# A change to a kernel

A Trainium2 kernel in raw Bass. Each change is traced through the code before it is run; then its result is given, and at the end why.

## The inputs

From the reference program:

~~~python
kernel_name = 'mk_decoder_preln_d2_seqx_r8_962f89'
~~~

The reference program's inputs, by name, type and shape:

~~~text
x: float32 [16, 64, 128]
ctx_1024: float32 [16, 64, 128]
mask_Bx1x1xS2_fk0: float32 [16, 1, 1, 64]
L0_attn_Wq: float32 [128, 128]
L0_attn_Wk: float32 [32, 128]
L0_attn_Wv: float32 [32, 128]
L0_attn_Wp: float32 [128, 128]
L0_attn_q_gain: float32 [16]
L0_xattn_Wq: float32 [128, 128]
L0_xattn_bq: float32 [128]
L0_xattn_Wk: float32 [128, 128]
L0_xattn_bk: float32 [128]
L0_xattn_Wv: float32 [128, 128]
L0_xattn_bv: float32 [128]
L0_xattn_Wo: float32 [128, 128]
L0_xattn_bo: float32 [128]
L0_ffn_gate_w: float32 [128, 8]
L0_ffn_w1: float32 [8, 128, 512]
L0_ffn_w2: float32 [8, 512, 128]
L0_ffn_w3: float32 [8, 128, 512]
L1_attn_Wqk_w: float32 [256, 128]
L1_attn_Wqk_b: float32 [256]
L1_attn_Wv_w: float32 [128, 128]
L1_attn_Wv_b: float32 [128]
L1_attn_Wn_w: float32 [16, 128]
L1_attn_Wn_b: float32 [16]
L1_attn_Wo_w: float32 [128, 128]
L1_attn_Wo_b: float32 [128]
L1_ffn_w1: float32 [128, 512]
L1_ffn_b1: float32 [512]
L1_ffn_w2: float32 [512, 128]
L1_ffn_b2: float32 [128]
~~~

## The kernel

This version passes the check below. Parts that the changes do not touch are left out, as marked.

~~~python
from contextlib import ExitStack
import numpy as np
import concourse.bass as bass
from concourse import mybir
F32 = mybir.dt.float32
BF16 = mybir.dt.bfloat16
ALU = mybir.AluOpType
ACT = mybir.ActivationFunctionType
X = mybir.AxisListType.X
P = 128
D = 128
BATCH, SEQ = 16, 64
NT = BATCH * SEQ // P
NQ = NT // 2
H, HD, NG, NR = 16, 8, 4, 4
E, F, FC = 8, 512, 4
SCALE = float(1.0 / np.sqrt(np.float32(HD)))
MASKED = -1.0e30
MAGIC = 1.5 * 2.0 ** 23
LN_EPS = 1e-5
RMS_EPS = float(np.finfo(np.float32).eps)
AUG = HD + 1
OW = H * AUG
FIX = 256.0
JITTER = 0.01
NB = 4
JOBS = [(j[0], int(j[1])) for j in (
    "A0 A1 A2 B0 B1 A3 B2 B3 A4 A5 B4 B5 D0 D1 A6 A7 B6 D2 B7 D3 D4 D5 D6 D7").split()]
URGENCY = {}
AHEAD = 3
LATENCY = 0.17
WARM = 0.22
def stages():
    st = {}
    def add(name, i, engine, cost, after, bank=None, emptied_by=()):
        st[name, i] = (engine, cost, [a for a in after if a and a[1] >= 0], bank, emptied_by)
    where = {j: n for n, j in enumerate(JOBS)}
    a_jobs = [n for n, (L, _) in enumerate(JOBS) if L == "A"]
    for n, (L, t) in enumerate(JOBS):
        def before(name):
            return name, n - 2
        A, masked = L == "A", L != "D"
        x_from = {"A": None, "B": ("update", where["A", t]), "D": ("addback", t // 2)}[L]
        if n >= AHEAD:
            add("stats", n, "vector", 0.6, [x_from])
        add("rstd", n, "pool", 0.5, [("stats", n)])
        add("front", n, "vector", 2.0 if A else 0.3, [("rstd", n), before("xT")])
        add("xT", n, "tensor", 0.1, [("front", n), before("proj")], "Mp", [("xTin", n)])
        add("xTin", n, "scalar", 0.2, [("xT", n), before("proj")])
        add("proj", n, "tensor", 0.1 if A else 0.7, [("xTin", n), L == "B" and ("textin", t // 2)], "Mp",
            [("qkvout" if A else "add", n)])
        if A:
            add("qkvout", n, "scalar", 0.4, [("proj", n), n >= 2 and ("rotB", a_jobs[max(a_jobs.index(n) - 2, 0)])])
            if a_jobs.index(n) < 2:
                add("qkvout", n, "scalar", 0.4, [("proj", n)])
            add("rotA", n, "vector", 1.1, [("qkvout", n)])
            add("rms", n, "pool", 3.6, [("rotA", n)])
            add("rotB", n, "vector", 2.4, [("rms", n), before("turn")])
        else:
            add("add", n, "vector", 0.5, [("proj", n), before("turn"), n >= 2 and JOBS[n - 2][0] != "A" and before("pad")])
            add("bias", n, "pool", 0.4, [("front", n), ("params", 0)])
            add("pad", n, "scalar", 1.0, [("add", n), before("turn"), ("params", 0)])
        add("turn", n, "tensor", 0.9 if A else 1.9, [("rotB" if A else "pad", n), before("scores")], "Sp", [("take", n)])
        add("take", n, "scalar", 0.9 if A else 1.6, [("turn", n), before("scores"), before("values")])
        add("scores", n, "tensor", 2.1 if A else 1.8, [("take", n)], "Sp", [("shift", n)])
        add("shift", n, "vector", 2.4 if masked else 1.1, [("scores", n), masked and before("exps"), before("tp1"), before("values")])
        if masked:
            add("exps", n, "scalar", 0.9, [("shift", n)])
            add("tp0", n, "tensor", 0.4, [("exps", n)], "Tp", [("tpin0", n)])
            add("tp1", n, "tensor", 0.4, [("tp0", n)], "Tp", [("tpin1", n)])
            add("tpin0", n, "scalar", 0.5, [("tp0", n), before("values")])
            add("tpin1", n, "scalar", 0.5, [("tp1", n), ("tpin0", n)])
        add("values", n, "tensor", 1.7, [("tpin1" if masked else "shift", n), ("take", n), before("yT")], "Op", [("norm", n)])
        add("norm", n, "vector", {"A": 2.7, "B": 0.9, "D": 0.5}[L], [("values", n), before("yT")])
        add("yT", n, "tensor", 0.1, [("norm", n), before("out")], "Op", [("yTin", n)])
        add("yTin", n, "scalar", 0.2, [("yT", n), before("out")])
        add("out", n, "tensor", 0.2, [("yTin", n)], "Op", [("update", n)])
        add("update", n, "vector", 0.4, [("out", n), ("bias", n)])
    add("params", 0, "vector", 0.3, [("front", where["A", 1])])
    add("tnorm", 0, "pool", 1.6, [("tsum", 0)])
    add("tnorm2", 0, "vector", 0.6, [("tnorm", 0)])
    for i in range(NQ):
        add("text", i, "tensor", 0.2, [], "Mp", [("textin", i)])
        add("textin", i, "scalar", 0.3, [("text", i)])
        add("tn", i, "vector", 0.4, [("tnorm2", 0), ("tnT", i - 1)])
        add("tnT", i, "tensor", 0.2, [("tn", i)], "Mp", [("tnin", i)])
        add("tnin", i, "scalar", 0.3, [("tnT", i)])
    for q in range(NQ):
        reused = ("weigh", E * (q - 1) - 1)
        add("pstats", q, "vector", 0.9, [("update", where["B", 2 * q + i]) for i in range(2)])
        add("prstd", q, "pool", 0.6, [("pstats", q)])
        add("pnorm", q, "vector", 0.5, [("prstd", q), reused, ("pT", q - 2)])
        add("pT", q, "tensor", 0.2, [("pnorm", q)], "Tp", [("pTin", q)])
        add("pTin", q, "scalar", 0.3, [("pT", q), q >= 2 and ("gu", E * FC * (q - 1) - 1)])
        add("logits", q, "tensor", 0.1, [("pTin", q)], "Mp", [("lgcopy", q)])
        add("lgcopy", q, "vector", 0.1, [("logits", q), ("routeB", q - 1)])
        add("routeA", q, "vector", 4.0, [("lgcopy", q)])
        add("zexp", q, "scalar", 0.2, [("routeA", q)])
        add("routeB", q, "vector", 1.2, [("zexp", q), reused])
        add("oT", q, "scalar", 0.3, [("down", E * FC * (q + 1) - 1), ("back", q - 1)])
        add("back", q, "tensor", 0.2, [("oT", q)], "Tp", [("addback", q)])
        add("addback", q, "vector", 0.3, [("back", q)])
    for k in range(NQ * E):
        add("weigh", k, "pool", 0.7, [("routeB", k // E), ("xwT", k - 2)])
        add("xwT", k, "tensor", 0.2, [("weigh", k)], "Tp", [("xwTin", k)])
        add("xwTin", k, "scalar", 0.3, [("xwT", k), k >= 2 and ("gu", FC * (k - 1) - 1)])
    for u in range(NQ * E * FC):
        q = u // (E * FC)
        add("gu", u, "tensor", 0.87, [("xwTin", u // FC), ("pTin", q)], f"FU{u % 2}", [("gate", u)])
        add("uo", u, "scalar", 0.53, [("gu", u), ("h", u - NB)])
        add("gate", u, "vector", 0.34, [("uo", u), ("down", u - NB)])
        add("h", u, "pool", 0.7, [("gate", u)])
        add("down", u, "tensor", 0.44, [("h", u), u % (E * FC) == 0 and ("oT", q - 1)])
    for p in range(NQ):
        add("gstats", p, "vector", 1.0, [("update", where["D", 2 * p + i]) for i in range(2)])
        add("gpow", p, "pool", 1.2, [("gstats", p)])
        add("gnorm", p, "vector", 1.3, [("gpow", p), ("zT", p - 1), ("tnT", NQ - 1)])
        add("gT", p, "tensor", 0.2, [("gnorm", p), ("zh1", p - 1)], "Tp", [("gTin", p)])
        add("gTin", p, "scalar", 0.3, [("gT", p), ("zh1", p - 1)])
        add("sim", p, "tensor", 0.4, [("gTin", p), ("tnin", NQ - 1)], "Mp", [("best", p)])
        add("best", p, "vector", 1.3, [("sim", p), ("pickT", p - 1)])
        add("pickT", p, "tensor", 0.2, [("best", p)], "Tp", [("pickin", p)])
        add("pickin", p, "scalar", 0.3, [("pickT", p), ("got", p - 1)])
        add("got", p, "tensor", 0.4, [("pickin", p)], "Op", [("gadd", p)])
        add("gadd", p, "vector", 1.3, [("got", p)])
        add("zpow", p, "pool", 0.6, [("gadd", p)])
        add("znorm", p, "vector", 0.5, [("zpow", p), ("gT", p)])
        add("zT", p, "tensor", 0.2, [("znorm", p)], "Tp", [("zTin", p)])
        add("zTin", p, "scalar", 0.3, [("zT", p), ("sim", p)])
        for k in range(2):
            add(f"zh{k}", p, "tensor", 0.9, [("zTin", p), k == 1 and ("zh0", p)], ("Tp", "Mp")[k], [(f"ha{k}", p)])
            add(f"ha{k}", p, "scalar", 0.5, [(f"zh{k}", p), (f"nodes{k}", p - 1), k == 1 and ("ha0", p)])
            add(f"nodes{k}", p, "vector", 2.0, [(f"ha{k}", p), (f"blend{k}", p - 1), k == 1 and ("nodes0", p)])
            add(f"blend{k}", p, "vector", (1.1, 3.1)[k], [(("mix", "gelu")[k], p), ("zout", p - 1)])
        add("mix", p, "pool", 4.2, [("gelu", p)])
        add("gelu", p, "scalar", 4.6, [("nodes0", p), ("nodes1", p), ("blend1", p - 1), ("blend0", p - 1)])
        add("zout", p, "tensor", 1.7, [("blend0", p), ("blend1", p)], "Mp", [("finish", p)])
        add("finish", p, "vector", 1.4, [("zout", p)])
    last = {}
    for n in range(1, len(JOBS)):
        if ("tp0", n) in st:
            done = max((m for m in range(n) if ("tp1", m) in st), default=-1)
            st["tp0", n][2].append(("tp1", done))
            st["tpin0", n][2].append(("tpin1", done))
    for name, i in sorted(st):
# ... lines 146 to 151 left out
def plan():
    st = stages()
    followers, path = {}, {}
    for s, (_, _, after, _, _) in st.items():
# ... lines 156 to 179 left out
    def ready_soon():
        return any(s[0] != "keep_warm" for e in engines for s in ready[e]) or any(ev[2] for ev in events)
    events = [(t, 1, ()) for t in free_at.values()]
    while events:
# ... lines 184 to 195 left out
        for e in engines:
            can = [s for s in ready[e] if not full.get(st[s][3])] if free_at[e] <= now else []
            if e == "tensor" and not can and free_at[e] <= now and ready_soon() and not 0 < units[0] < NQ * E * FC:
                order[e].append(("keep_warm", 0))
                free_at[e] = now + WARM
                events.append((free_at[e], 1, ()))
            if can:
# ... lines 203 to 205 left out
                if st[s][3]:
                    full[st[s][3]] = len(st[s][4])
                units[0] += s[0] == "gu"
                free_at[e] = now + st[s][1]
                events += [(free_at[e], 1, ()), (free_at[e] + LATENCY, 0, s)]
    assert sum(s in st for o in order.values() for s in o) == len(st)
    return order
def build(nc, d, out):
    ctx = ExitStack()
    with ctx:
        def sb(name, shape, dt=F32):
            return ctx.enter_context(nc.sbuf_tensor(name, shape, dt))
        def sem(name):
            return ctx.enter_context(nc.semaphore(name))
        def carve(tensor):
            at = [0]
            def take(*shape):
                n = int(np.prod(shape))
                ap = tensor[:, at[0]:at[0] + n]
                at[0] += n
                return ap.rearrange("p (a b) -> p a b", b=shape[1]) if len(shape) == 2 else ap
            return take
        x = sb("x", [P, NT, D])
        text = sb("text", [P, NT, D])
        textT = sb("textT", [P, NT, P])
        tnormT = sb("tnormT", [P, NT, P])
# ... lines 232 to 239 left out
        w_qkv, w_p, gain = param(192), param(D), param(20)
        params = sb("params", [P, d["params"].shape[1]])
        param = carve(params)
        w_in, w_out, b_in, b_out = {}, {}, {}, {}
        for L, n in (("B", 384), ("D", 400)):
# ... lines 245 to 266 left out
        text_sum = sb("text_sum", [P, NT])
        minus_half, half_ = sb("minus_half", [P, 20]), sb("half", [P, 20])
        small = sb("small", [P, 4])
        xn = sb("xn", [P, 2, D])
        xint = sb("xint", [P, 2, D], BF16)
        gam = sb("gam", [P, 4, 1])
        xnT = sb("xnT", [P, 2, P])
        xintT = sb("xintT", [P, 2, P], BF16)
        qkv = sb("qkv", [P, 2, 192])
        proj = sb("proj", [P, 2, 400])
        sq = sb("sq", [P, 2, 20, HD])
        rr, rk = sb("rr", [P, 2, 20]), sb("rk", [P, 20])
        rms = sb("rms", [P, 2, 2, 20])
        fac = sb("fac", [P, 2, 20])
        qn, m1, m2 = (sb(n, [P, 20, HD]) for n in ("qn", "m1", "m2"))
        gav = sb("gav", [P, 1])
        qpad = sb("qpad", [P, 2, NR, NG, 32])
        kpad = sb("kpad", [P, 2, NR, NG, 32])
        kpad_m = sb("kpad_m", [P, 2, NR, NG, 32])
        vtok = sb("vtok", [P, 2, NG * HD])
        qT = sb("qT", [P, 2, NR, P])
        kbd = sb("kbd", [P, 2, NR, 2, 64])
        vbd = sb("vbd", [P, 2, 8, 2, 2 * AUG])
        probs = sb("probs", [P, 2, H, 64])
        mx = sb("mx", [P, H])
        pT = sb("pT", [P, 2, 8, P])
        rden = sb("rden", [P, H])
        nexp = sb("nexp", [P, 2, H])
        y = sb("y", [P, 2, H, HD])
        yint = sb("yint", [P, 2, D], BF16)
        ygam = sb("ygam", [P, 2, 1])
        yT = sb("yT", [P, 2, P])
        yintT = sb("yintT", [P, 2, P], BF16)
        qt = sb("qt", [P, D])
        xall = sb("xall", [P, 2, 2, D])
        xallT = sb("xallT", [P, 2, 2, P])
        xw = sb("xw", [P, 2, 2, D])
        xwT = sb("xwT", [P, 2, 2, P])
        th = sb("th", [P, NB, 256])
        hh = sb("hh", [P, NB, 256])
        uu = sb("uu", [P, NB, 256])
        oT = sb("oT", [P, 2, P])
        base, hot, kept, zz = (sb(n, [P, 2, 2, E]) for n in ("base", "hot", "kept", "zz"))
        thr, zsum = sb("thr", [P, 2, 2]), sb("zsum", [P, 2, 2])
        first, tied, absl = sb("first", [P, 2]), sb("tied", [P, 2, E]), sb("absl", [P, 2, E])
        wt = sb("wt", [P, 2, 2, E])
        xz = sb("xz", [P, 2, D])
        xzT = sb("xzT", [P, 2, P])
        sim, sim2 = sb("sim", [P, 2, 64]), sb("sim2", [P, 2, 64])
        best = [sb(f"best{i}", [P, 2]) for i in range(2)]
        pick = sb("pick", [P, 2, P])
        pickT = sb("pickT", [P, 2, P])
        ha, hi_, hn, g0, g1 = (sb(n, [P, 2, 512]) for n in ("ha", "hi", "hn", "g0", "g1"))
        hd, fo = sb("hd", [P, 2, 512]), sb("fo", [P, 2 * D])
        hq = sb("hq", [P, FC, 256])
        b1x = sb("b1x", [P, FC])
        quarter = sb("quarter", [P, 1])
        Sp = ctx.enter_context(nc.psum_tensor("Sp", [P, 1024], F32))
        FU = ctx.enter_context(nc.psum_tensor("FU", [P, 2, 512], F32))
        Tp = ctx.enter_context(nc.psum_tensor("Tp", [P, 512], F32))
        Op = ctx.enter_context(nc.psum_tensor("Op", [P, 512], F32))
        Mp = ctx.enter_context(nc.psum_tensor("Mp", [P, 512], F32))
        AC = ctx.enter_context(nc.psum_tensor("AC", [P, 512], F32))
# ... lines 330 to 338 left out
        S = {n: sem("S_" + n) for n in (
            "var_ready rstd_ready xn_ready xT_mm xT_in proj_mm turn_mm act_took scores_mm shifted "
            "pT_mm pT_in pv_mm y_ready yT_mm yT_in out_mm x_updated "
            "biased qkv_in rms_ready rms_in rotated added padded probs_ready n_in").split()}
        C = {n: sem("C_" + n) for n in "var_ready rstd_ready xn_ready xT_mm xT_in logits_mm z_ready zexp_ready wt_ready xw_ready xwT_mm xwT_in "
             "lg_in gu_mm u_in gated h_ready down_mm oT_in back_mm x_updated".split()}
        G = {n: sem("G_" + n) for n in "var_ready powers_ready xn_ready xT_mm xT_in sim_mm pick_ready pickT_mm pickT_in got_mm x_updated".split()}
        Z = {n: sem("Z_" + n) for n in "b1_ready var_ready rstd_ready xn_ready xT_mm xT_in h_mm h_in node_ready f_ready gelu_ready mixed hq_ready out_mm fin".split()}
# ... lines 347 to 349 left out
        def nth(n, kinds):
            return sum(k in kinds for k in kind[:n])
        def job(L, t):
            return JOBS.index((L, t))
        block = ctx.enter_context(nc.Block())
        @block.sync
        def _(sp):
            sp.dma_start(params_a[:, :], d["params_a"]).then_inc(dma_param_a, 16)
            sp.dma_start(text[:, :, :], d["ctx"].rearrange("(t p) n -> p t n", p=P)).then_inc(dma_text, 16)
            sp.dma_start(params[:, :], d["params"]).then_inc(dma_param, 16)
            for e in range(E):
                sp.dma_start(w1s[:, e, :], d["w1"][e]).then_inc(dma_w[e], 16)
# ... lines 362 to 368 left out
        PRESETS = 13
        @block.gpsimd
        def _(pool):
# ... lines 372 to 385 left out
            def power(o, base, exponent):
                return nc.gpsimd.tensor_tensor(o, base, exponent[:, 0:o.shape[1]], ALU.pow)
            def unit_h(u):
                pool.wait_ge(C["gated"], u + 1)
                pool.wait_ge(C["u_in"], u + 1)
                nc.gpsimd.tensor_tensor(hh[:, u % NB, :], hh[:, u % NB, :], uu[:, u % NB, :], ALU.mult)\
                    .then_inc(C["h_ready"], 1)
            def rstd_one(n):
                t = tile[n]
                pool.wait_ge(S["var_ready"], n + 1)
                power(rstd[:, t:t + 1], powed[:, 0, t:t + 1], minus_half).then_inc(S["rstd_ready"], 1)
            def add_out_bias(n):
                t = tile[n]
                pool.wait_ge(dma_param, 16)
                pool.wait_ge(S["xn_ready"], n + 1)
                nc.gpsimd.tensor_tensor(x[:, t, :], x[:, t, :], b_out[kind[n]], ALU.add).then_inc(S["biased"], 1)
            def weigh(k):
                q, e = divmod(k, E)
                pool.wait_ge(C["wt_ready"], q + 1)
                if k >= 2:
                    pool.wait_ge(C["xwT_mm"], k - 1)
                nc.gpsimd.tensor_tensor(xw[:, k % 2, :, :], xall[:, q % 2, :, :],
                                        wt[:, q % 2, :, e:e + 1].to_broadcast([P, 2, D]), ALU.mult).then_inc(C["xw_ready"], 1)
            def mix(p):
                a, b = g0[:, 0, :], g1[:, 0, :]
                pool.wait_ge(Z["gelu_ready"], 2 * p + 1)
                pool.wait_ge(Z["f_ready"], 2 * p + 1)
                nc.gpsimd.tensor_tensor(b, b, a, ALU.subtract).then_inc(pool_step, 1)
                pool.wait_ge(pool_step, 2 * p + 1)
                nc.gpsimd.tensor_tensor(b, b, hi_[:, 0, :], ALU.mult).then_inc(pool_step, 1)
                pool.wait_ge(pool_step, 2 * p + 2)
                nc.gpsimd.tensor_tensor(b, b, a, ALU.add).then_inc(Z["mixed"], 1)
            def rms_power(n):
                i = nth(n, "A")
                pool.wait_ge(S["rms_ready"], i + 1)
                power(rms[:, i % 2, 1, :], rms[:, i % 2, 0, :], minus_half).then_inc(S["rms_in"], 1)
            def text_norms(_):
                pool.wait_ge(tsum_ready, 1)
                power(norms[:, :], text_sum[:, :], half_).then_inc(tnorm_ready, 1)
            def rstd_experts(q):
                tt = slice(2 * q, 2 * q + 2)
                pool.wait_ge(C["var_ready"], q + 1)
                power(rstd[:, tt], powed[:, 0, tt], minus_half).then_inc(C["rstd_ready"], 1)
            def powers_match(p):
                tt = slice(2 * p, 2 * p + 2)
                pool.wait_ge(G["var_ready"], p + 1)
                power(rstd[:, tt], powed[:, 0, tt], minus_half)
                power(xnorm[:, tt], powed[:, 1, tt], half_).then_inc(G["powers_ready"], 1)
            def rstd_last(p):
                tt = slice(2 * p, 2 * p + 2)
                pool.wait_ge(Z["var_ready"], p + 1)
                power(rstd[:, tt], powed[:, 0, tt], minus_half).then_inc(Z["rstd_ready"], 1)
# ... lines 438 to 442 left out
        def _(pe):
            mm, tr = nc.tensor.matmul, nc.tensor.transpose
            reader = {}
            def fill(bank, *readers):
                for r in reader.get(bank, ()):
                    pe.wait_ge(*r)
                reader[bank] = readers
# ... lines 450 to 455 left out
            def gate_up(u):
                q, e, c = u // (E * FC), u // FC % E, u % FC
                if q == 0 and c == 0:
                    pe.wait_ge(dma_w[e], 48)
                if c == 0:
                    pe.wait_ge(C["xT_in"], q + 1)
                    pe.wait_ge(C["xwT_in"], u // FC + 1)
                fill(f"FU{u % 2}", (C["gated"], u + 1))
                mm(FU[:, u % 2, 0:256], w1s[:, e, c * P:c * P + P], xallT[:, q % 2, :, :].rearrange("p t n -> p (t n)"),
                   start=True, stop=True)
                mm(FU[:, u % 2, 256:512], w3s[:, e, c * P:c * P + P], xwT[:, (u // FC) % 2, :, :].rearrange("p t n -> p (t n)"),
                   start=True, stop=True).then_inc(C["gu_mm"], 1)
            def down(u):
                q, e, c = u // (E * FC), u // FC % E, u % FC
                if e == 0 and c == 0:
                    fill("AC", (C["oT_in"], q + 1))
                pe.wait_ge(C["h_ready"], u + 1)
                mm(AC[:, 0:256], w2s[:, e, c, :], hh[:, u % NB, :], start=(e == 0 and c == 0),
                   stop=(e == E - 1 and c == FC - 1)).then_inc(C["down_mm"], 1)
            def turn_x(n):
                fill("Mp", (S["xT_in"], n + 1))
                pe.wait_ge(S["xn_ready"], n + 1)
                if kind[n] == "A":
                    ins = tr(Mp[:, 0:64].bitcast(BF16), xint[:, n % 2, :], identb[:, :])
                else:
                    ins = tr(Mp[:, 0:P], xn[:, n % 2, :], ident)
                ins.then_inc(S["xT_mm"], 1)
            def project(n):
# ... lines 484 to 498 left out
                else:
                    mm(Mp[:, 0:400], xnT[:, b, :], w_in["D"], start=True, stop=True).then_inc(S["proj_mm"], 1)
            def turn(n):
                L, b = kind[n], n % 2
                fill("Sp", (S["act_took"], n + 1))
# ... lines 504 to 516 left out
                ins.then_inc(S["turn_mm"], 1)
            def scores(n):
                L, b = kind[n], n % 2
                fill("Sp", (S["shifted"], n + 1))
# ... lines 521 to 536 left out
            def turn_probs(n, k):
                i = nth(n, "AB")
                fill("Tp", (S["pT_in"], 2 * i + k + 1))
                pe.wait_ge(S["probs_ready"], i + 1)
                flat = probs[:, i % 2, :, :].rearrange("p h k -> p (h k)")
                for j in range(4):
                    ins = tr(Tp[:, j * P:j * P + P], flat[:, (4 * k + j) * P:(4 * k + j) * P + P], ident)
                ins.then_inc(S["pT_mm"], 1)
            def values(n):
                L, b = kind[n], n % 2
                fill("Op", (S["y_ready"], n + 1))
# ... lines 548 to 557 left out
            def turn_y(n):
                b = n % 2
                fill("Op", (S["yT_in"], n + 1))
                pe.wait_ge(S["y_ready"], n + 1)
                if kind[n] == "A":
                    ins = tr(Op[:, 0:64].bitcast(BF16), yint[:, b, :], identb[:, :])
                else:
                    ins = tr(Op[:, 0:P], y[:, b, :, :].rearrange("p h c -> p (h c)"), ident)
                ins.then_inc(S["yT_mm"], 1)
            def project_out(n):
                b = n % 2
                fill("Op", (S["x_updated"], n + 1))
                pe.wait_ge(S["yT_in"], n + 1)
                if kind[n] == "A":
                    ins = mm(Op[:, 0:D], yintT[:, b, :], tern[:, 192:320], start=True, stop=True)
                else:
                    ins = mm(Op[:, 0:D], yT[:, b, :], w_out[kind[n]], start=True, stop=True)
                ins.then_inc(S["out_mm"], 1)
            def turn_two(bank, name, src, signal, *readers):
                fill(name, *readers)
                for i in range(2):
                    ins = tr(bank[:, i * P:i * P + P], src[:, i, :], ident)
                ins.then_inc(signal, 1)
            def turn_text(i):
                pe.wait_ge(dma_text, 16)
                turn_two(Mp, "Mp", text[:, 2 * i:2 * i + 2, :], text_mm, (text_in, i + 1))
            def turn_tnorm(i):
                pe.wait_ge(tn_ready, i + 1)
                turn_two(Mp, "Mp", xz, tn_mm, (tn_in, i + 1))
            def turn_quarter(q):
                pe.wait_ge(C["xn_ready"], q + 1)
                turn_two(Tp, "Tp", xall[:, q % 2, :, :], C["xT_mm"], (C["xT_in"], q + 1))
            def logits(q):
                fill("Mp", (C["lg_in"], q + 1))
                pe.wait_ge(C["xT_in"], q + 1)
                for i in range(2):
                    ins = mm(Mp[:, E * i:E * i + E], xallT[:, q % 2, i, :], gate_w, start=True, stop=True)
                ins.then_inc(C["logits_mm"], 1)
            def turn_weighed(k):
                pe.wait_ge(C["xw_ready"], k + 1)
                turn_two(Tp, "Tp", xw[:, k % 2, :, :], C["xwT_mm"], (C["xwT_in"], k + 1))
            def turn_back(q):
                pe.wait_ge(C["oT_in"], q + 1)
                turn_two(Tp, "Tp", oT, C["back_mm"], (C["x_updated"], q + 1))
            def turn_match(p):
                pe.wait_ge(G["xn_ready"], p + 1)
                turn_two(Tp, "Tp", xz, G["xT_mm"], (G["xT_in"], p + 1))
            def similarity(p):
                fill("Mp", (G["pick_ready"], p + 1))
                pe.wait_ge(G["xT_in"], p + 1)
                pe.wait_ge(tn_in, NQ)
                for i in range(2):
                    for half in range(2):
                        c = slice(64 * half, 64 * half + 64)
                        ins = mm(Mp[c, 64 * i:64 * i + 64], xzT[:, i, c], tnormT[:, 2 * p + i, c], start=True, stop=True)
                ins.then_inc(G["sim_mm"], 1)
            def turn_pick(p):
                pe.wait_ge(G["pick_ready"], p + 1)
                turn_two(Tp, "Tp", pick, G["pickT_mm"], (G["pickT_in"], p + 1))
            def get_rows(p):
                fill("Op", (G["x_updated"], p + 1))
                pe.wait_ge(G["pickT_in"], p + 1)
                for i in range(2):
                    ins = mm(Op[:, P * i:P * i + P], pickT[:, i, :], text[:, 2 * p + i, :], start=True, stop=True)
                ins.then_inc(G["got_mm"], 1)
            def turn_last(p):
                pe.wait_ge(Z["xn_ready"], p + 1)
                turn_two(Tp, "Tp", xz, Z["xT_mm"], (Z["xT_in"], p + 1))
            def hidden(k):
                def piece(p):
                    bank, name = ((Tp, "Tp"), (Mp, "Mp"))[k]
                    fill(name, (Z["h_in"], 2 * p + k + 1))
                    pe.wait_ge(Z["xT_in"], p + 1)
                    for i in range(2):
                        c = 2 * k + i
                        ins = mm(bank[:, 256 * i:256 * i + 256], f_w1[:, c * P:c * P + P],
                                 xzT[:, :, :].rearrange("p t n -> p (t n)"), start=True, stop=True)
                    ins.then_inc(Z["h_mm"], 1)
                return piece
            def last_out(p):
                fill("Mp", (Z["fin"], p + 1))
                pe.wait_ge(Z["hq_ready"], 2 * p + 2)
                for i in range(2):
                    for c in range(FC):
                        ins = mm(Mp[:, P * i:P * i + P], hq[:, c, P * i:P * i + P], f_w2[:, c, :],
                                 start=(c == 0), stop=(c == FC - 1))
                ins.then_inc(Z["out_mm"], 1)
            def keep_warm(_):
                fill("FU0")
                mm(FU[:, 0, :], identb[:, :], causal_b[:, :].unsqueeze(1).to_broadcast([P, 8, 64]), start=True, stop=True)
            pieces = dict(keep_warm=keep_warm, xT=turn_x, proj=project, turn=turn, scores=scores, tp0=lambda n: turn_probs(n, 0),
                          tp1=lambda n: turn_probs(n, 1), values=values, yT=turn_y, out=project_out,
                          text=turn_text, tnT=turn_tnorm, pT=turn_quarter, logits=logits, xwT=turn_weighed,
                          gu=gate_up, down=down, back=turn_back, gT=turn_match, sim=similarity, pickT=turn_pick,
                          got=get_rows, zT=turn_last, zh0=hidden(0), zh1=hidden(1), zout=last_out)
            for stage, i in order["tensor"]:
                pieces[stage](i)
        @block.scalar
        def _(act):
            act.dma_start(x[:, :, :], d["x"].rearrange("(t p) n -> p t n", p=P)).then_inc(dma_x, 16)
            act.dma_start(consts[:, :], d["consts"]).then_inc(dma_const, 16)
            def copy(o, i):
                return nc.scalar.activation(o, i, ACT.Copy)
            def copy_two(o, bank):
                return copy(o.rearrange("p t n -> p (t n)"), bank[:, 0:256])
            def unit_out(u):
                act.wait_ge(C["gu_mm"], u + 1)
                if u >= NB:
                    act.wait_ge(C["h_ready"], u - NB + 1)
                nc.scalar.activation(th[:, u % NB, :], FU[:, u % 2, 0:256], ACT.Tanh, scale=0.5)
                copy(uu[:, u % NB, :], FU[:, u % 2, 256:512]).then_inc(C["u_in"], 1)
            def x_turned(n):
                b = n % 2
                act.wait_ge(S["xT_mm"], n + 1)
                if n >= 2:
                    act.wait_ge(S["proj_mm"], n - 1)
                if kind[n] == "A":
                    copy(xintT[:, b, :], Mp[:, 0:64].bitcast(BF16)).then_inc(S["xT_in"], 1)
                else:
                    copy(xnT[:, b, :], Mp[:, 0:P]).then_inc(S["xT_in"], 1)
            def qkv_out(n):
                i = nth(n, "A")
                act.wait_ge(S["proj_mm"], n + 1)
                if i >= 2:
                    act.wait_ge(S["rotated"], i - 1)
                nc.scalar.activation(sq[:, i % 2, :, :].rearrange("p s c -> p (s c)"), Mp[:, 0:160], ACT.Square)
                copy(qkv[:, i % 2, :], Mp[:, 0:192]).then_inc(S["qkv_in"], 1)
            def pad(n):
                L, b, i = kind[n], n % 2, nth(n, "BD")
                act.wait_ge(S["added"], i + 1)
                if n >= 2:
                    act.wait_ge(S["turn_mm"], n - 1)
                kp = kpad_m if L == "B" else kpad
                for half in range(2):
                    c = slice(64 * half, 64 * half + 64)
                    o = slice(AUG * half, AUG * half + HD)
                    for dst, at in ((qpad, 0), (kp, D)):
                        ins = copy(dst[c, b, :, :, o].rearrange("p r g c -> p (r g) c"),
                                   proj[c, b, at:at + D].rearrange("p (s c) -> p s c", c=HD))
                    if L == "B":
                        t, a = tile[n], AUG * half + HD
                        act.wait_ge(mask_ready, 1)
                        ins = copy(kp[c, b, :, :, a:a + 1].rearrange("p r g c -> p (r g) c"),
                                   mask_neg[c, t:t + 1].unsqueeze(2).to_broadcast([64, H, 1]))
                ins.then_inc(S["padded"], 1)
                if L == "D":
                    j = nth(n, "D")
                    if j >= 2:
                        act.wait_ge(S["y_ready"], job("D", j - 2) + 1)
                    nc.scalar.activation(nexp[:, j % 2, :], proj[:, b, 384:400], ACT.Exp, scale=-1.0)\
                        .then_inc(S["n_in"], 1)
            def take(n):
                L, b = kind[n], n % 2
                act.wait_ge(S["turn_mm"], n + 1)
                if n >= 2:
                    act.wait_ge(S["scores_mm"], n - 1)
                    act.wait_ge(S["pv_mm"], n - 1)
                copy(qT[:, b, :, :].rearrange("p r n -> p (r n)"), Sp[:, 0:512])
                nr, j = (1, 2) if L == "A" else (NR, 8)
                for g in range(2):
                    nc.scalar.activation(kbd[:, b, 0:nr, g, :], Sp[:, 512:512 + 64 * nr].rearrange("p (r k) -> p r k", k=64),
                                         ACT.Copy, scale=gmask[:, g:g + 1])
                vv = Sp[:, 768:768 + 32 * j].rearrange("p (a j w c) -> p a j w c", a=2, j=j, w=2)
                for w_ in range(2):
                    c = slice(64 * w_, 64 * w_ + 64)
                    ins = copy(vbd[c, b, 0:j, :, AUG * w_:AUG * w_ + HD].rearrange("p j a c -> p a j c"), vv[c, :, :, w_, :])
                ins.then_inc(S["act_took"], 1)
            def exps(n):
                i = nth(n, "AB")
                act.wait_ge(S["shifted"], n + 1)
                e = probs[:, i % 2, :, :].rearrange("p h k -> p (h k)")
                nc.scalar.activation(e, e, ACT.Exp, scale=SCALE).then_inc(S["probs_ready"], 1)
            def probs_turned(n, k):
                b = n % 2
                act.wait_ge(S["pT_mm"], 2 * nth(n, "AB") + k + 1)
                if n >= 2:
                    act.wait_ge(S["pv_mm"], n - 1)
                copy(pT[:, b, 4 * k:4 * k + 4, :].rearrange("p j n -> p (j n)"), Tp[:, :]).then_inc(S["pT_in"], 1)
            def y_turned(n):
                b = n % 2
                act.wait_ge(S["yT_mm"], n + 1)
                if n >= 2:
                    act.wait_ge(S["out_mm"], n - 1)
                if kind[n] == "A":
                    copy(yintT[:, b, :], Op[:, 0:64].bitcast(BF16)).then_inc(S["yT_in"], 1)
                else:
                    copy(yT[:, b, :], Op[:, 0:P]).then_inc(S["yT_in"], 1)
            def text_turned(i):
                act.wait_ge(text_mm, i + 1)
                copy_two(textT[:, 2 * i:2 * i + 2, :], Mp).then_inc(text_in, 1)
            def tnorm_turned(i):
                act.wait_ge(tn_mm, i + 1)
                copy_two(tnormT[:, 2 * i:2 * i + 2, :], Mp).then_inc(tn_in, 1)
            def quarter_turned(q):
                act.wait_ge(C["xT_mm"], q + 1)
                if q >= 2:
                    act.wait_ge(C["gu_mm"], E * FC * (q - 1))
                copy_two(xallT[:, q % 2, :, :], Tp).then_inc(C["xT_in"], 1)
            def route_exps(q):
                act.wait_ge(C["z_ready"], q + 1)
                flat = zz[:, :, :, :].rearrange("p k t e -> p (k t e)")
                nc.scalar.activation(flat, flat, ACT.Exp).then_inc(C["zexp_ready"], 1)
            def weighed_turned(k):
                act.wait_ge(C["xwT_mm"], k + 1)
                if k >= 2:
                    act.wait_ge(C["gu_mm"], FC * (k - 1))
                copy_two(xwT[:, k % 2, :, :], Tp).then_inc(C["xwT_in"], 1)
            def experts_out(q):
                act.wait_ge(C["down_mm"], E * FC * (q + 1))
                if q:
                    act.wait_ge(C["back_mm"], q)
                copy_two(oT[:, :, :], AC).then_inc(C["oT_in"], 1)
            def match_turned(p):
                act.wait_ge(G["xT_mm"], p + 1)
                if p:
                    act.wait_ge(Z["h_mm"], 2 * p)
                copy_two(xzT[:, :, :], Tp).then_inc(G["xT_in"], 1)
            def pick_turned(p):
                act.wait_ge(G["pickT_mm"], p + 1)
                if p:
                    act.wait_ge(G["got_mm"], p)
                copy_two(pickT[:, :, :], Tp).then_inc(G["pickT_in"], 1)
            def last_turned(p):
                act.wait_ge(Z["xT_mm"], p + 1)
                act.wait_ge(G["sim_mm"], p + 1)
                copy_two(xzT[:, :, :], Tp).then_inc(Z["xT_in"], 1)
            def hidden_out(k):
                def piece(p):
                    act.wait_ge(Z["h_mm"], 2 * p + k + 1)
                    act.wait_ge(Z["b1_ready"], 1)
                    if p:
                        act.wait_ge(Z["node_ready"], 2 * p + k - 1)
                    for i in range(2):
                        ins = nc.scalar.activation(ha[:, k, 256 * i:256 * i + 256], (Tp, Mp)[k][:, 256 * i:256 * i + 256],
                                                   ACT.Identity, bias=b1x[:, 2 * k + i:2 * k + i + 1], scale=FIX)
                    ins.then_inc(Z["h_in"], 1)
                return piece
            def gelus(p):
                for k in range(2):
                    act.wait_ge(Z["node_ready"], 2 * p + k + 1)
                    if p:
                        act.wait_ge(Z["hq_ready"], 2 * p)
                    nc.scalar.activation(g0[:, k, :], hn[:, k, :], ACT.Gelu, scale=0.25)
                    nc.scalar.activation(g1[:, k, :], hn[:, k, :], ACT.Gelu, bias=quarter[:, :], scale=0.25)\
                        .then_inc(Z["gelu_ready"], 1)
            pieces = dict(xTin=x_turned, qkvout=qkv_out, pad=pad, take=take, exps=exps,
# ... lines 804 to 810 left out
        def _(dve):
            v = nc.vector
            count = [0]
            def link(ins):
                count[0] += 1
                ins.then_inc(step, 1)
                dve.wait_ge(step, count[0])
            def moments(tiles):
                for t in tiles:
                    ins = v.bn_stats(stats[:, t, :], x[:, t, :])
                link(ins)
                for t in tiles:
                    ins = v.bn_aggr(mv[:, t, :], stats[:, t, :])
                link(ins)
                tt = slice(tiles[0], tiles[-1] + 1)
                return v.tensor_scalar(powed[:, 0, tt], mv[:, tt, 1], LN_EPS, None, ALU.add)
            def normalise(o, t):
                return v.tensor_scalar(o, x[:, t, :], mv[:, t, 0:1], rstd[:, t:t + 1], ALU.subtract, ALU.mult)
            def quantise(src, g, o):
                link(v.tensor_reduce(small[:, 0:1], src, X, ALU.max, apply_absolute_value=True))
                link(v.tensor_scalar(g, small[:, 0:1], 1e-8, 1.0 / 127.0, ALU.max, ALU.mult))
                link(v.reciprocal(small[:, 1:2], g))
                link(v.tensor_scalar(qt[:, :], src, small[:, 1:2], 127.0, ALU.mult, ALU.min))
                link(v.tensor_scalar(qt[:, :], qt[:, :], -128.0, MAGIC, ALU.max, ALU.add))
                return v.tensor_scalar(o, qt[:, :], MAGIC, None, ALU.subtract)
# ... lines 836 to 841 left out
            def job_stats(n):
                L, t = kind[n], tile[n]
                if L == "B":
                    dve.wait_ge(S["x_updated"], job("A", t) + 1)
                if L == "D":
                    dve.wait_ge(C["x_updated"], t // 2 + 1)
                moments([t]).then_inc(S["var_ready"], 1)
# ... lines 849 to 876 left out
            def front(n):
                L, t, b = kind[n], tile[n], n % 2
                dve.wait_ge(S["rstd_ready"], n + 1)
                if n >= 2:
                    dve.wait_ge(S["xT_mm"], n - 1)
                if L == "A":
                    link(normalise(xn[:, b, :], t))
                    quantise(xn[:, b, :], gam[:, nth(n, "A") % 4, :], xint[:, b, :]).then_inc(S["xn_ready"], 1)
                else:
                    normalise(xn[:, b, :], t).then_inc(S["xn_ready"], 1)
# ... lines 887 to 923 left out
            def add_bias(n):
                L, b = kind[n], n % 2
                w = 384 if L == "B" else 400
                dve.wait_ge(S["proj_mm"], n + 1)
                if n >= 2:
                    dve.wait_ge(S["turn_mm"], n - 1)
                    if kind[n - 2] == "D":
                        dve.wait_ge(S["n_in"], nth(n - 1, "D"))
                v.tensor_tensor(proj[:, b, 0:w], Mp[:, 0:w], b_in[L], ALU.add).then_inc(S["added"], 1)
            def shift(n):
                dve.wait_ge(S["scores_mm"], n + 1)
                if kind[n] == "D":
                    dve.wait_ge(S["pv_mm"], n - 1)
                    v.tensor_tensor(pT[:, n % 2, :, :], Sp[:, :].rearrange("p (j n) -> p j n", j=8),
                                    causalT.unsqueeze(1).to_broadcast([P, 8, P]), ALU.mult).then_inc(S["shifted"], 1)
                    return
                i = nth(n, "AB")
                if i >= 2:
                    dve.wait_ge(S["pT_mm"], 2 * (i - 1))
                if n:
                    dve.wait_ge(S["shifted"], n)
                sc = Sp[:, :].rearrange("p (h k) -> p h k", h=H)
                link(v.tensor_reduce(mx[:, :], sc, X, ALU.max))
                v.tensor_tensor(probs[:, i % 2, :, :], sc, mx[:, :].unsqueeze(2).to_broadcast([P, H, 64]), ALU.subtract)\
                    .then_inc(S["shifted"], 1)
            def norm(n):
                L, b = kind[n], n % 2
                dve.wait_ge(S["pv_mm"], n + 1)
                if n >= 2:
                    dve.wait_ge(S["yT_mm"], n - 1)
                o = Op[:, 0:2 * OW].rearrange("p (a s c) -> p a s c", a=2, c=AUG)
                if L == "D":
                    j = nth(n, "D")
                    dve.wait_ge(S["n_in"], j + 1)
                else:
                    if n:
                        dve.wait_ge(S["y_ready"], n)
                    v.reciprocal(rden[0:64, :], o[0:64, 0, :, HD])
                    link(v.reciprocal(rden[64:128, :], o[64:128, 1, :, HD]))
                for half in range(2):
                    c = slice(64 * half, 64 * half + 64)
                    f = nexp[c, j % 2, :] if L == "D" else rden[c, :]
                    ins = v.tensor_tensor(y[c, b, :, :], o[c, half, :, 0:HD],
                                          f.unsqueeze(2).to_broadcast([64, H, HD]), ALU.mult)
                if L == "A":
                    link(ins)
                    ins = quantise(y[:, b, :, :].rearrange("p h c -> p (h c)"), ygam[:, b, :], yint[:, b, :])
                ins.then_inc(S["y_ready"], 1)
            def update(n):
                L, t, b = kind[n], tile[n], n % 2
                dve.wait_ge(S["out_mm"], n + 1)
                if L == "A":
                    link(v.tensor_tensor(small[:, 3:4], ygam[:, b, :], alphas[:, 3:4], ALU.mult))
                    v.scalar_tensor_tensor(x[:, t, :], Op[:, 0:D], small[:, 3:4], x[:, t, :], ALU.mult, ALU.add)\
                        .then_inc(S["x_updated"], 1)
                else:
                    dve.wait_ge(S["biased"], nth(n, "BD") + 1)
                    v.tensor_tensor(x[:, t, :], x[:, t, :], Op[:, 0:D], ALU.add).then_inc(S["x_updated"], 1)
            def two(t0):
                return x[:, t0:t0 + 2, :].rearrange("p t n -> p (t n)")
            it = iota8.unsqueeze(1).to_broadcast([P, 2, E])
            def both(a):
                return a.unsqueeze(1).to_broadcast([P, 2, 2, E])
            def top(k):
                link(v.tensor_reduce(thr[:, k, :], base[:, k, :, :], X, ALU.max))
                link(v.tensor_tensor(tied[:, :, :], base[:, k, :, :], thr[:, k, :].unsqueeze(2).to_broadcast([P, 2, E]),
                                     ALU.is_equal))
                link(v.scalar_tensor_tensor(tied[:, :, :], tied[:, :, :], -64.0, it, ALU.mult, ALU.add))
                link(v.tensor_reduce(first[:, :], tied[:, :, :], X, ALU.min))
                link(v.tensor_tensor(hot[:, k, :, :], tied[:, :, :], first[:, :].unsqueeze(2).to_broadcast([P, 2, E]),
                                     ALU.is_equal))
# ... lines 995 to 1009 left out
            def route_b(q):
                dve.wait_ge(C["zexp_ready"], q + 1)
                if q >= 2:
                    dve.wait_ge(C["xw_ready"], E * (q - 1))
                link(v.tensor_tensor(zz[:, :, :, :], zz[:, :, :, :], kept[:, :, :, :], ALU.mult))
                link(v.tensor_reduce(zsum[:, :, :], zz[:, :, :, :], X, ALU.add))
                link(v.reciprocal(zsum[:, :, :], zsum[:, :, :]))
                link(v.scalar_tensor_tensor(hot[:, :, :, :], hot[:, :, :, :], 0.5,
                                            zsum[:, :, :].unsqueeze(3).to_broadcast([P, 2, 2, E]), ALU.mult, ALU.mult))
                v.tensor_tensor(wt[:, q % 2, :, :], hot[:, 0, :, :], hot[:, 1, :, :], ALU.add).then_inc(C["wt_ready"], 1)
            def gate(u):
                dve.wait_ge(C["u_in"], u + 1)
                if u >= NB:
                    dve.wait_ge(C["down_mm"], u - NB + 1)
                v.scalar_tensor_tensor(hh[:, u % NB, :], th[:, u % NB, :], 1.0, FU[:, u % 2, 0:256], ALU.add, ALU.mult)\
                    .then_inc(C["gated"], 1)
            def best_row(p):
# ... lines 1027 to 1030 left out
                link(v.tensor_reduce(best[0][:, :], sc, X, ALU.max))
                link(v.tensor_tensor(sim[:, :, :], sc, best[0][:, :].unsqueeze(2).to_broadcast([P, 2, 64]), ALU.is_equal))
                link(v.scalar_tensor_tensor(sim2[:, :, :], sim[:, :, :], -1024.0, iota64.unsqueeze(1).to_broadcast([P, 2, 64]),
                                            ALU.mult, ALU.add))
                link(v.tensor_reduce(best[1][:, :], sim2[:, :, :], X, ALU.min))
# ... lines 1036 to 1040 left out
            def nodes(p, k):
                dve.wait_ge(Z["h_in"], 2 * p + k + 1)
                if p:
                    dve.wait_ge(Z["gelu_ready"], 2 * p - 1 + k)
                hi, n_ = hi_[:, k, :], hn[:, k, :]
                link(v.tensor_scalar(hi, ha[:, k, :], MAGIC, MAGIC, ALU.add, ALU.subtract))
                link(v.tensor_scalar(n_, hi, 1.0 / 64, -63.0 / 128, ALU.mult, ALU.add))
                v.tensor_scalar(n_, n_, MAGIC, MAGIC, ALU.add, ALU.subtract).then_inc(Z["node_ready"], 1)
                dve.wait_ge(Z["node_ready"], 2 * p + k + 1)
                v.scalar_tensor_tensor(hi, hi, 1.0 / 64, n_, ALU.mult, ALU.subtract).then_inc(Z["f_ready"], 1)
# ... lines 1051 to 1066 left out
            def finish(p):
                dve.wait_ge(Z["out_mm"], p + 1)
                if p:
                    dve.wait_ge(Z["fin"], p)
                link(v.tensor_tensor(fo[:, :].rearrange("p (t n) -> p t n", t=2), Mp[:, 0:256].rearrange("p (t n) -> p t n", t=2),
                                     f_b2.unsqueeze(1).to_broadcast([P, 2, D]), ALU.add))
                link(v.tensor_scalar(fo[:, :], fo[:, :], FIX, MAGIC, ALU.mult, ALU.add))
                link(v.tensor_scalar(fo[:, :], fo[:, :], MAGIC, 1.0 / FIX, ALU.subtract, ALU.mult))
                v.tensor_tensor(two(2 * p), two(2 * p), fo[:, :], ALU.add).then_inc(Z["fin"], 1)
            def text_inverse(_):
                dve.wait_ge(tnorm_ready, 1)
                link(v.tensor_scalar(norms[:, :], norms[:, :], 1e-12, None, ALU.max))
                link(v.reciprocal(norms[:, :], norms[:, :]))
            def with_params(_):
                dve.wait_ge(dma_param, 16)
                v.tensor_scalar(b1x[:, :], f_b1, FIX, None, ALU.mult).then_inc(Z["b1_ready"], 1)
                v.tensor_scalar(mask_neg[:, :], mask, float(-1e9 / np.float64(SCALE)), None, ALU.mult).then_inc(mask_ready, 1)
            def text_normalised(i):
                if i:
                    dve.wait_ge(tn_mm, i)
                for j in range(2):
                    ins = v.tensor_scalar(xz[:, j, :], text[:, 2 * i + j, :], norms[:, 2 * i + j:2 * i + j + 1], None, ALU.mult)
                ins.then_inc(tn_ready, 1)
            def add_back(q):
                dve.wait_ge(C["back_mm"], q + 1)
                v.tensor_tensor(two(2 * q), two(2 * q), Tp[:, 0:256], ALU.add).then_inc(C["x_updated"], 1)
            def experts_stats(q):
                dve.wait_ge(S["x_updated"], job("B", 2 * q + 1) + 1)
                moments([2 * q, 2 * q + 1]).then_inc(C["var_ready"], 1)
            def experts_norm(q):
                dve.wait_ge(C["rstd_ready"], q + 1)
                if q >= 2:
                    dve.wait_ge(C["xT_mm"], q - 1)
                    dve.wait_ge(C["xw_ready"], E * (q - 1))
                for i in range(2):
                    ins = normalise(xall[:, q % 2, i, :], 2 * q + i)
                ins.then_inc(C["xn_ready"], 1)
            def logits_out(q):
                dve.wait_ge(C["logits_mm"], q + 1)
                v.tensor_copy(base[:, 0, :, :].rearrange("p t e -> p (t e)"), Mp[:, 0:2 * E]).then_inc(C["lg_in"], 1)
            def match_stats(p):
                dve.wait_ge(S["x_updated"], job("D", 2 * p + 1) + 1)
                link(moments([2 * p, 2 * p + 1]))
                v.tensor_scalar(powed[:, 1, 2 * p:2 * p + 2], mv[:, 2 * p:2 * p + 2, 1], float(D), None, ALU.mult)\
                    .then_inc(G["var_ready"], 1)
# ... lines 1112 to 1125 left out
            def add_rows(p):
                dve.wait_ge(G["got_mm"], p + 1)
                v.tensor_tensor(two(2 * p), two(2 * p), Op[:, 0:256], ALU.add).then_inc(G["x_updated"], 1)
                dve.wait_ge(G["x_updated"], p + 1)
                moments([2 * p, 2 * p + 1]).then_inc(Z["var_ready"], 1)
            def last_norm(p):
                dve.wait_ge(Z["rstd_ready"], p + 1)
                dve.wait_ge(G["xT_mm"], p + 1)
                for i in range(2):
                    ins = normalise(xz[:, i, :], 2 * p + i)
                ins.then_inc(Z["xn_ready"], 1)
# ... lines 1137 to 1149 left out
    def heads(m, axis, order=order):
        shape = m.shape[:axis] + (H, HD) + m.shape[axis + 1:]
        return np.take(m.reshape(shape), order, axis).reshape(m.shape)
    def qk(m, axis):
        return heads(m, axis, qk_order)
    def wide(v, n=P):
        return np.broadcast_to(np.asarray(v, f).reshape(1, -1), (n, np.asarray(v).size))
# ... lines 1157 to 1175 left out
    params = [qk(a[n + "Wq"], 1), qk(a[n + "Wk"], 1), heads(a[n + "Wv"], 1), heads(a[n + "Wo"], 0)]
# ... lines 1177 to 1184 left out
    def side_by_side(parts):
        return np.ascontiguousarray(np.concatenate([np.asarray(i).reshape(P, -1) for i in parts], 1).astype(f, copy=False))
# ... lines 1187 to 1192 left out
def kernel(**inputs):
    from concourse import bacc
    from concourse.bass_utils import run_bass_kernel_spmd
    nc = bacc.Bacc("TRN2", target_bir_lowering=False, num_devices=1)
    arrays, d = {}, {}
    for name, a in layout(inputs).items():
        arrays[f"in_{name}"] = a
        d[name] = nc.dram_tensor(f"in_{name}", a.shape, mybir.dt.from_np(a.dtype), kind="ExternalInput").ap()
    out = nc.dram_tensor("out", (NT * P, D), F32, kind="ExternalOutput").ap()
    build(nc, d, out)
    r = run_bass_kernel_spmd(nc, [arrays], core_ids=[0])
    return np.asarray(r.results[0]["out"]).reshape(BATCH, SEQ, D)
~~~

## The check

Each version is built for the chip and then run in the instruction-level simulator with its race detector on. The run must end, and the outputs must be finite and agree with the reference within bounds. A version can fail by a data race, a semaphore race, a deadlock, NaN or inf, wrong values, a read of memory that it has not written, or a refusal by the build. The simulator fills memory that was never written with NaN and refuses most reads of bytes that still belong to an earlier tile. The race detector takes semaphore waits and drains, with what follows from them, as order. Queue order serves between TensorE's matmuls and transposes, except in the row-tile case below; on another engine it does not order a compute instruction's write after an earlier compute instruction's read, whatever the distance. It also counts as data races, when nothing orders them, two engines on one PSUM bank and 32-partition quadrant, reads included; two matmuls from different row tiles of one tiling mode into one bank and quadrant; and two Pool instructions in which different Q7 cores both read or both write the same 16 partitions, the cores being counted from each operand's start partition. A wait on an engine's compute instruction covers its earlier compute instructions. Most reads of SBUF or PSUM bytes last written under another tensor's name are refused, padding included.

## Change 1, to the kernel above

~~~diff
--- before.py
+++ after.py
@@ -25,8 +25,14 @@
 JITTER = 0.01
 NB = 4
 JOBS = [(j[0], int(j[1])) for j in (
-    "A0 A1 A2 B0 B1 A3 B2 B3 A4 A5 B4 B5 D0 D1 A6 A7 B6 D2 B7 D3 D4 D5 D6 D7").split()]
-URGENCY = {}
+    "A0 A1 A2 A3 B0 B1 A4 B2 B3 A5 B4 A6 B5 B6 A7 D0 B7 D1 D2 D3 D4 D5 D6 D7").split()]
+URGENCY = {
+    'bias': -10, 'gnorm': 30, 'gu': 30, 'h': 10, 'logits': -10, 'mix': 30,
+    'out': 100, 'pT': -30, 'params': -100, 'proj': 30, 'rotA': 30, 'rotB': 30,
+    'routeA': 100, 'routeB': -30, 'scores': 30, 'shift': -30, 'sim': 30, 'text': -10,
+    'tnT': -10, 'tnin': -30, 'tp1': 100, 'turn': -100, 'uo': 30, 'values': -100,
+    'xT': 100, 'xTin': -100, 'xwT': -100, 'xwTin': 100, 'yTin': 100, 'zT': -10,
+    'zexp': 10, 'zh1': -100, 'zpow': -100}
 AHEAD = 3
 LATENCY = 0.17
 WARM = 0.22
@@ -59,7 +65,8 @@
         else:
             add("add", n, "vector", 0.5, [("proj", n), before("turn"), n >= 2 and JOBS[n - 2][0] != "A" and before("pad")])
             add("bias", n, "pool", 0.4, [("front", n), ("params", 0)])
-            add("pad", n, "scalar", 1.0, [("add", n), before("turn"), ("params", 0)])
+            add("pad", n, "scalar", 1.0, [("add", n), before("turn"), ("params", 0),
+                                          L == "D" and t >= 4 and ("norm", where["D", t - 4])])
         add("turn", n, "tensor", 0.9 if A else 1.9, [("rotB" if A else "pad", n), before("scores")], "Sp", [("take", n)])
         add("take", n, "scalar", 0.9 if A else 1.6, [("turn", n), before("scores"), before("values")])
         add("scores", n, "tensor", 2.1 if A else 1.8, [("take", n)], "Sp", [("shift", n)])
@@ -291,7 +298,7 @@
         mx = sb("mx", [P, H])
         pT = sb("pT", [P, 2, 8, P])
         rden = sb("rden", [P, H])
-        nexp = sb("nexp", [P, 2, H])
+        nexp = sb("nexp", [P, 4, H])
         y = sb("y", [P, 2, H, HD])
         yint = sb("yint", [P, 2, D], BF16)
         ygam = sb("ygam", [P, 2, 1])
@@ -702,9 +709,9 @@
                 ins.then_inc(S["padded"], 1)
                 if L == "D":
                     j = nth(n, "D")
-                    if j >= 2:
-                        act.wait_ge(S["y_ready"], job("D", j - 2) + 1)
-                    nc.scalar.activation(nexp[:, j % 2, :], proj[:, b, 384:400], ACT.Exp, scale=-1.0)\
+                    if j >= 4:
+                        act.wait_ge(S["y_ready"], job("D", j - 4) + 1)
+                    nc.scalar.activation(nexp[:, j % 4, :], proj[:, b, 384:400], ACT.Exp, scale=-1.0)\
                         .then_inc(S["n_in"], 1)
             def take(n):
                 L, b = kind[n], n % 2
@@ -962,7 +969,7 @@
                     link(v.reciprocal(rden[64:128, :], o[64:128, 1, :, HD]))
                 for half in range(2):
                     c = slice(64 * half, 64 * half + 64)
-                    f = nexp[c, j % 2, :] if L == "D" else rden[c, :]
+                    f = nexp[c, j % 4, :] if L == "D" else rden[c, :]
                     ins = v.tensor_tensor(y[c, b, :, :], o[c, half, :, 0:HD],
                                           f.unsqueeze(2).to_broadcast([64, H, HD]), ALU.mult)
                 if L == "A":
~~~

### Trace

1. The diff, hunk by hunk.
 - `JOBS` is reordered: A0 to A3 occupy 0-3, B0 is 4, B1 5, A4 6, B2 7, B3 8, A5 9, B4 10, A6 11, B5 12, B6 13, A7 14, D0 15, B7 16, and D1 to D7 occupy 17-23.
 - `URGENCY` gains weights by stage name.
 - The `pad` stage of a D job gains a dependency on `norm` of the D job four tiles earlier.
 - `nexp` grows from `[P, 2, H]` to `[P, 4, H]`.
 - `pad` waits on `S["y_ready"]` from `j >= 4` and writes `nexp[:, j % 4, :]`.
 - `norm` reads `nexp[c, j % 4, :]`.

2. nexp slots. D job j sits at n = 15, 17, 18, 19, 20, 21, 22, 23 for j = 0..7, so t equals j. Writes go to slots 0,1,2,3,0,1,2,3. `norm` computes `j = nth(n, "D")`, the same count, and waits `S["n_in"], j + 1` before reading. Trip j=0 writes slot 0 with no y wait; j=3 writes slot 3; j=4 (n=20) waits `y_ready >= job("D", 0) + 1 = 16`; j=7 (n=23) waits `job("D", 3) + 1 = 20`. `norm` increments y_ready on its final instruction, after both halves have read nexp. Writer and reader use the same modulus, and the wait names exactly the previous occupant.

3. Can that wait deadlock? ACT's pad(20) waits for norm(15). The planned dependency is `L == "D" and t >= 4 and ("norm", where["D", t - 4])`, the same job. norm(15) needs values(15), which needs take(15) on ACT; that stage precedes norm(15) in the plan and so stands ahead of pad(20) in ACT order. For t < 4 the entry is False and the `if a` filter drops it. Code and plan agree.

4. The proj slot against the Exp that follows `padded`. Could add_bias overwrite columns 384:400 before the Exp reads them? n=16 (B7, slot 0): kind[14] is A, and the previous proj user in slot 0 is n=12; `turn_mm >= 15` covers turn(12), which follows pad(12). n=17 (D1, slot 1): kind[15] is D, so it waits `n_in >= nth(16,"D") = 1`, D0's Exp. n=18 (slot 0): kind[16] is B, `turn_mm >= 17` covers pad(16), and no D has used slot 0. n=19: `n_in >= nth(18,"D") = 2`, which is D1. n=20: `nth(19,"D") = 3`, D2. n=23: `nth(22,"D") = 6`, D5 at n=21. Each needed Exp is named, and the plan holds add(n) behind `before("pad")`.

5. probs, indexed by `i % 2` over A and B jobs. For n=16, i = 15; the slot's previous user is i=13, at n=13. The wait is `pT_mm >= 2 * 14 = 28`, both transposes of i=0..13. The plan holds shift(16) behind tp1(14), and the tp0 chain puts tp1(13) before that. No masked job now has D at n-2. mx is protected by `dve.wait_ge(S["shifted"], n)`, including shift(16) after the D shift at 15, which increments the same semaphore.

6. Four A jobs in a row: does `gam[:, nth(n, "A") % 4, :]` come round too soon? A4 (n=6) reuses slot 0. front(6) follows xT(4) in the plan; xT(4) follows front(4), which follows stats(4), which follows update(0). A0's whole attention is therefore finished. A5 (n=9) follows xT(7), for which B2 needs update of A2, after A1. The write comes after `link(normalise(...))` and further links, so earlier DVE reads are covered. qkv and sq use `i % 2` with `rotated >= i - 1`; for A3 the plan names rotB of a_jobs[1]. rotate_a and rotate_b are partly left out.

7. Stats at n=3 are now A3's. AHEAD is still 3 and A0, A1, A2 still occupy the first three positions, so the special start covers the same tiles. job_stats(3) has no update to wait for, rightly, since x tile 3 is input data. B jobs follow their A jobs: B0 (4) after A0, B4 (10) after A4 (6), B5 (12) after A5 (9), B6 (13) after A6 (11), B7 (16) after A7 (14).

8. Does D0 at 15 ahead of B7 make a cycle? D0 needs addback(0), which needs B0 and B1 (4, 5). Expert group 3 needs B7 at 16, which needs nothing from groups 1 to 3. D1 needs addback(0); D2 and D3 need addback(1), from B2 and B3; D6 and D7 need addback(3), after B7. `job("B", 2 * q + 1) + 1` is still an upper bound for both tiles, since B and D remain in numeric order. No cycle.

9. URGENCY. Every key is a stage name present in `stages()`. It alters only choices among ready stages; how plan applies the sign is left out. Two places are sensitive to choice.
 First, ygam: norm(n) of an A job writes `ygam[:, b, :]` while update(n-2) reads it, and the printed deps hold norm(n) only behind values(n) and yT(n-2), not update(n-2). A wrong value would need values(n) issued ahead of out(n-2). out(n-2) becomes ready when yTin(n-2) empties Op, so it competes from that moment; `'out': 100` and `'values': -100` push these far apart, in the safe direction if a larger number is served first. Not proven, because the selection line is left out.

10. Second, Tp: pT(q) holds Tp until pTin(q), which for q >= 2 needs gu(E*FC*(q-1)-1), and that needs xwT(E*(q-1)-1) in Tp. pnorm(q) waits only for that weigh, so pT(q) taken before that last xwT would stall the plan and trip its assert. For q=2 this needs B5 (n=12) updated before the last transpose of group 0. Between B1 and B5 stand A4, B2, B3, A5, B4, A6: by the planned costs about 11 µs of vector time per A and 5 per B, some 50 µs before gates and routing are added. Group 0 is 32 units of about 1.3 µs on TensorE, and that transpose comes near its end. Possible, not shown.

11. Banks and counters under reordering. `fill` records each bank's reader as the tensor order is emitted, so a new interleaving waits for whichever consumer came last: keep_warm on FU0 waits for gated, and gate itself waits for u_in, so both readers are done. The Trainium skill's PSUM page asks for guarding by bank and quadrant; waiting by named bank does that. small[:, 3:4] is reused safely, since out(n+1) follows a fill of Op that waited x_updated.

12. Parameters: `'params': -100` may move with_params later, while add has no dependency on it and reads b_in. The project branch that would carry a dma_param wait is left out, so this rests unseen. pad itself waits `mask_ready`, and add_out_bias waits dma_param.

13. Weighing. No printed line yields a certain fault. The riskiest new access is the Exp write to `nexp[:, j % 4, :]`, closed by `act.wait_ge(S["y_ready"], job("D", j - 4) + 1)`. What remains are schedule-dependent doubts: a stall over Tp, then a stale ygam, both decided in unseen lines. The forecast is a pass.

Verdict before the run: it passes the check (chance of passing: 82 in 100).

### Result

The version passed the check.

## Why change 1 passed

A near version deadlocked:

~~~text
DeadlockException: Deadlock detected!
simulate(): machine quiescent with 18 timeline(s) still parked — deadlock:
  Core 0: DVE waits for ACT, ACT waits for DVE.
  Core 0: DVE is stuck at I-6283 (EventSemaphore, just before kernel.py:1030): C_u_in (Sem169) is 85 and must be >= 86. ACT I-4453 (Activation, kernel.py:666) would add 1, but comes 3 instructions after I-4449, where ACT is stuck; 42 more instructions would add to it.
  Core 0: ACT is stuck at I-4449 (Activation, kernel.py:713): S_y_ready (Sem141) is 17 and must be >= 18. DVE I-6298 (TensorTensor, kernel.py:972) would add 1, but comes 10 instructions after I-6283, where DVE is stuck; 6 more instructions would add to it.
[cut]
~~~

From that version to this one:

~~~diff
--- before.py
+++ after.py
@@ -66,5 +66,6 @@
             add("add", n, "vector", 0.5, [("proj", n), before("turn"), n >= 2 and JOBS[n - 2][0] != "A" and before("pad")])
             add("bias", n, "pool", 0.4, [("front", n), ("params", 0)])
-            add("pad", n, "scalar", 1.0, [("add", n), before("turn"), ("params", 0)])
+            add("pad", n, "scalar", 1.0, [("add", n), before("turn"), ("params", 0),
+                                          L == "D" and t >= 4 and ("norm", where["D", t - 4])])
         add("turn", n, "tensor", 0.9 if A else 1.9, [("rotB" if A else "pad", n), before("scores")], "Sp", [("take", n)])
         add("take", n, "scalar", 0.9 if A else 1.6, [("turn", n), before("scores"), before("values")])
@@ -298,5 +299,5 @@
         pT = sb("pT", [P, 2, 8, P])
         rden = sb("rden", [P, H])
-        nexp = sb("nexp", [P, 2, H])
+        nexp = sb("nexp", [P, 4, H])
         y = sb("y", [P, 2, H, HD])
         yint = sb("yint", [P, 2, D], BF16)
@@ -709,7 +710,7 @@
                 if L == "D":
                     j = nth(n, "D")
-                    if j >= 2:
-                        act.wait_ge(S["y_ready"], job("D", j - 2) + 1)
-                    nc.scalar.activation(nexp[:, j % 2, :], proj[:, b, 384:400], ACT.Exp, scale=-1.0)\
+                    if j >= 4:
+                        act.wait_ge(S["y_ready"], job("D", j - 4) + 1)
+                    nc.scalar.activation(nexp[:, j % 4, :], proj[:, b, 384:400], ACT.Exp, scale=-1.0)\
                         .then_inc(S["n_in"], 1)
             def take(n):
@@ -969,5 +970,5 @@
                 for half in range(2):
                     c = slice(64 * half, 64 * half + 64)
-                    f = nexp[c, j % 2, :] if L == "D" else rden[c, :]
+                    f = nexp[c, j % 4, :] if L == "D" else rden[c, :]
                     ins = v.tensor_tensor(y[c, b, :, :], o[c, half, :, 0:HD],
                                           f.unsqueeze(2).to_broadcast([64, H, HD]), ALU.mult)
~~~

The place that broke in the near version was the D-job Exp, whose wait on an earlier `norm` the planner did not know.

In the near version the printed `pad` stage had only `add`, `before("turn")` and `params`, while its code waited `S["y_ready"], job("D", j - 2) + 1`. The message shows ACT there at 17, needing 18: that is j = 3 (D3), waiting for D1 at n = 17. DVE stood earlier at `dve.wait_ge(C["u_in"], u + 1)` with u = 85, and D1's multiply, which would raise `y_ready`, came 10 instructions later. The Activation that DVE needed came 3 instructions after ACT's stop. The cycle follows from the message.

Here the stage carries `L == "D" and t >= 4 and ("norm", where["D", t - 4])`, the job the code waits for, so the two queues come from one schedule that respects the wait. Four slots move the first wait to D4, which needs D0's `norm`. `j % 4` stands in both writer and reader, so the wait names the slot's last reader.

The first kernel had the two-slot wait without the edge and passed. Likely its own order put each `norm` early enough; its schedule is not printed. The four slots without the edge, or the edge without them: not run.

On a chip. No chip run of this version is shown, and a pass in the simulator leaves that open.

The trace in hindsight. Steps 2 and 3 decided it: slot arithmetic, then plan edge matching the code's wait. Step 3 asked the very question the near version's message answers, though it did not say that the wait it replaced had lacked an edge.

Step 10 is false in "pnorm(q) waits only for that weigh": the stage lists `("prstd", q)`, `reused` and `("pT", q - 2)`. Its 50 µs recounts: three A at 11.6 and three B at 5.1 give 50.1. Step 12's "pad itself waits `mask_ready`" holds for B jobs only: that wait stands under `if L == "B":`.

Steps 9, 10 and 12 rested on the left-out selection in `plan` or on `project`, and step 6 partly on the rotate functions. The pass settles, for this schedule in the simulator, the Tp stall, the stale `ygam` and the parameter load; it says nothing of other schedules.

To carry over. When a job order or urgency table is changed in a kernel whose queues come from a planner, check that each cross-engine wait in the code, slot-reuse waits included, has a matching edge in the plan.
